# A change to a kernel

A Trainium2 kernel in Tile for eight cores. Each change is traced through the code before it is run; then its result is given, and at the end why.

## The inputs

From the reference program:

~~~python
kernel_name = 'mk_prb_d2_jaxref_r8_cc65b2'
~~~

The reference program's inputs, by name, type and shape, before any split over the cores:

~~~text
L0_attn_x: bfloat16 [16, 512, 128]
L0_attn_Wq: bfloat16 [128, 128]
L0_attn_Wk: bfloat16 [128, 128]
L0_attn_Wv: bfloat16 [128, 128]
L0_attn_Wo: bfloat16 [128, 128]
L0_attn_biases: bfloat16 [16, 65]
L0_attn_tau: bfloat16 [16]
L0_ffn_w_gate: bfloat16 [352, 128]
L0_ffn_w_up: bfloat16 [352, 128]
L0_ffn_w_down: bfloat16 [128, 352]
L1_attn_w_qkv: bfloat16 [128, 384]
L1_attn_w_out: bfloat16 [128, 128]
L1_ffn_gate_w: bfloat16 [4, 128]
L1_ffn_eg: bfloat16 [4, 344, 128]
L1_ffn_eu: bfloat16 [4, 344, 128]
L1_ffn_ed: bfloat16 [4, 128, 344]
L1_ffn_sg: bfloat16 [344, 128]
L1_ffn_su: bfloat16 [344, 128]
L1_ffn_sd: bfloat16 [128, 344]
~~~

## The kernel

This version passes the check below.

~~~python
import numpy as np
import ml_dtypes
import concourse.bass as bass
import concourse.tile as tile
from concourse import mybir
F32 = mybir.dt.float32
BF = mybir.dt.bfloat16
I32 = mybir.dt.int32
ACT = mybir.ActivationFunctionType
OP = mybir.AluOpType
AX = mybir.AxisListType
SEG = {0: 0, 1: 512, 3: 896, 2: 1024}
ONE = {"h0", "kz1", "rp", "w32", "hq", "z1", "ex1", "wq", "x1b", "x0b", "o1", "ob", "sg0"}
NEG = -1.0e30
def input_shard_spec():
    return {"L0_attn_x": (("core_a", "core_b", "hbm"), None, None)}
def _consts():
    p = np.arange(128)
    ident = np.eye(128, dtype=np.float32)
    rot = np.zeros((128, 128), np.float32)
    for o in range(128):
        h, d = divmod(o, 8)
        if d < 4:
            rot[h * 8 + d + 4, o] = -1.0
        else:
            rot[h * 8 + d - 4, o] = 1.0
    rev = ident[:, ::-1]
    amask = (p[:, None] <= p[None, :]).astype(np.float32)
    kvm = (p[:, None] // 8 == (np.arange(144) // 9)[None, :]).astype(np.float32)
    cs = np.zeros((128, 4, 2, 4, 4), np.float32)
    for j in range(4):
        for lb in range(4):
            cs[:, j, 0, lb, :] = -1.0 if j <= lb else 0.0
            cs[:, j, 1, lb, :] = 0.0 if j <= lb else 1.0
    ones = np.ones((128, 16), np.float32)
    cbf = np.concatenate([ident, rot, rev, amask, kvm, cs.reshape(128, 128), ones], 1)
    S = 8.0 ** -0.25
    invf = 1.0 / 10000.0 ** (np.arange(4) / 4.0)
    ang = np.arange(512)[None, :] * invf[p % 4][:, None]
    cos, sin = np.cos(ang) * S, np.sin(ang) * S
    kz = ((p[:, None] // 8) % 4 == np.arange(4)[None, :]).astype(np.float32)
    irow = 1.0 / (128.0 * np.arange(4)[None, :] + p[:, None] + 1.0)
    nvm = np.zeros((128, 4, 128), np.float32)
    for s in range(2):
        for lb in range(4):
            for r in range(4):
                nvm[s * 16 + lb * 4 + r, lb, 32 * r:32 * r + 32] = 1.0
    cf = np.concatenate([cos, sin, nvm.reshape(128, 512), kz, irow], 1)
    return cbf.astype(ml_dtypes.bfloat16), cf.astype(np.float32)
def kernel(tc, ins, outs):
    from contextlib import ExitStack
    nc = tc.nc
    out = outs[0]
    V, G, A, T = nc.vector, nc.gpsimd, nc.scalar, nc.tensor
    stack = ExitStack()
    with stack:
        cp = stack.enter_context(tc.tile_pool(name="cp", bufs=1))
        wk = stack.enter_context(tc.tile_pool(name="wk", bufs=2))
        ep = stack.enter_context(tc.tile_pool(name="ep", bufs=4))
        am = stack.enter_context(tc.tile_pool(name="am", bufs=4))
        qp = stack.enter_context(tc.tile_pool(name="qp", bufs=1))
        dr = stack.enter_context(tc.tile_pool(name="dr", bufs=2, space=bass.MemoryType.DRAM))
        pS = stack.enter_context(tc.tile_pool(name="pS", bufs=2, space=bass.MemoryType.PSUM))
        pO = stack.enter_context(tc.tile_pool(name="pO", bufs=1, space=bass.MemoryType.PSUM))
        pM = stack.enter_context(tc.tile_pool(name="pM", bufs=3, space=bass.MemoryType.PSUM))
        uid = [0]
        def ct(shape, dt, nm):
            uid[0] += 1
            return cp.tile(shape, dt, name=f"{nm}_{uid[0]}")
        def wt(shape, dt, nm):
            return wk.tile(shape, dt, name=nm, bufs=1 if nm in ONE else 2)
        def mt(shape=(128, 512), dt=F32):
            return pM.tile(list(shape), dt, name="m")
        def mm(o, l, r, start, stop=False):
            return T.matmul(o, l, r, start=start, stop=stop, skip_group_check=True)
        cbf_np, cf_np = _consts()
        cbf_d = nc.inline_tensor(cbf_np, name="cbf")
        cf_d = nc.inline_tensor(cf_np, name="cf")
        cbf = ct([128, cbf_np.shape[1]], BF, "cbf")
        cf = ct([128, cf_np.shape[1]], F32, "cf")
        x_d = ins["L0_attn_x"]
        xs = []
        for b in range(2):
            t = ct([128, 4, 128], BF, "x")
            nc.sync.dma_start(out=t[:], in_=x_d[b].rearrange("(p t) d -> p t d", t=4))
            xs.append(t)
        nc.scalar.dma_start(out=cbf[:], in_=cbf_d[:, :])
        o_ = 0
        ident, rot, rev = cbf[:, 0:128], cbf[:, 128:256], cbf[:, 256:384]
        amask = cbf[:, 384:512]
        kvmask = cbf[:, 512:656]
        csel = cbf[:, 656:784].rearrange("p (j m) -> p j m", j=4)
        ones = cbf[:, 784:800]
        cossin = cf[:, 0:1024].rearrange("p (s l) -> p s l", s=2)
        nvmask = cf[:, 1024:1536].rearrange("p (b m) -> p b m", b=4)
        kzm = cf[:, 1536:1540]
        irow = cf[:, 1540:1544]
        def load(nm, shape, ap, eng):
            t = ct(shape, BF, nm)
            eng.dma_start(out=t[:], in_=ap)
            return t
        wqkvo = ct([128, 4, 128], BF, "wqkvo")
        for i, nm in enumerate("qkvo"):
            (nc.sync if i % 2 else nc.scalar).dma_start(out=wqkvo[:, i, :], in_=ins["L0_attn_W" + nm][:, :])
        nc.sync.dma_start(out=cf[:], in_=cf_d[:, :])
        prow = ct([16, 320], BF, "prow")
        G.memset(prow[:, 0:127], NEG)
        G.memset(prow[:, 192:320], 0.0)
        nc.gpsimd.dma_start(out=prow[:, 127:192], in_=ins["L0_attn_biases"][:, :])
        prow_d = dr.tile([16, 320], BF, name="prow_d")
        nc.gpsimd.dma_start(out=prow_d[:], in_=prow[:])
        toep = ct([128, 16, 192], BF, "toep")
        nc.gpsimd.dma_start(out=toep[:], in_=bass.AP(prow_d[:].tensor, prow_d[:].offset, [[1, 128], [320, 16], [1, 192]]))
        tau = ct([128, 16], BF, "tau")
        nc.gpsimd.dma_start(out=tau[:], in_=ins["L0_attn_tau"][:].unsqueeze(0).broadcast_to((128, 16)))
        def load_rows(nm, w, n, alloc=ct):
            t = alloc([128, 3, 128], BF, nm)
            nfull = n // 128
            nc.sync.dma_start(out=t[:, 0:nfull, :], in_=w[0:nfull * 128, :].rearrange("(c p) k -> p c k", p=128))
            nc.scalar.dma_start(out=t[0:n - nfull * 128, nfull, :], in_=w[nfull * 128:n, :])
            return t
        wn = ct([128, 1120], BF, "wn")
        G.memset(wn[96:128, 864:1120], 0.0)
        nc.scalar.dma_start(out=wn[:, 0:352], in_=ins["L0_ffn_w_down"][:, :])
        for i, nm in enumerate(("gate", "up")):
            w = ins["L0_ffn_w_" + nm]
            nc.sync.dma_start(out=wn[:, 352 + 256 * i:608 + 256 * i].rearrange("p (c k) -> p c k", c=2), in_=w[0:256, :].rearrange("(c p) k -> p c k", p=128))
            nc.scalar.dma_start(out=wn[0:96, 864 + 128 * i:992 + 128 * i], in_=w[256:352, :])
        wqkv1 = load("wqkv1", [128, 384], ins["L1_attn_w_qkv"][:, :], nc.sync)
        wout1 = load("wout1", [128, 128], ins["L1_attn_w_out"][:, :], nc.scalar)
        gw_n = load("gw", [4, 128], ins["L1_ffn_gate_w"][:, :], nc.sync)
        eps_t = ct([128, 4], F32, "eps")
        G.memset(eps_t[:], 1e-5)
        mhalf = ct([128, 4], F32, "mh")
        G.memset(mhalf[:], -0.5)
        def layernorm(src, b, nm, want_f32=True):
            st = wt([128, 4, 6], F32, "st")
            mv = wt([128, 4, 2], F32, "mv")
            for i in range(4):
                V.bn_stats(out=st[:, i, :], in_=src[:, i, :])
            for i in range(4):
                V.bn_aggr(out=mv[:, i, :], in_=st[:, i, :])
            rs = wt([128, 4], F32, "rs")
            G.tensor_tensor(out=rs[:], in0=mv[:, :, 1], in1=eps_t[:], op=OP.add)
            G.tensor_tensor(out=rs[:], in0=rs[:], in1=mhalf[:], op=OP.pow)
            xb = wt([128, 4, 128], BF, nm + "b")
            if want_f32:
                xf = wt([128, 4, 128], F32, nm + "f")
                for i in range(4):
                    V.tensor_scalar(out=xf[:, i, :], in0=src[:, i, :], scalar1=mv[:, i, 0:1], scalar2=rs[:, i:i + 1], op0=OP.subtract, op1=OP.mult)
                A.activation(out=xb[:], in_=xf[:], func=ACT.Copy)
            else:
                xf = None
                for i in range(4):
                    V.tensor_scalar(out=xb[:, i, :], in0=src[:, i, :], scalar1=mv[:, i, 0:1], scalar2=rs[:, i:i + 1], op0=OP.subtract, op1=OP.mult)
            return xf, xb
        def transpose4(src, nm, eng):
            ps = mt([128, 4, 128], BF)
            for i in range(4):
                T.transpose(ps[:, i, :], src[:, i, :], ident)
            dst = wt([128, 512], BF, nm)
            o = dst[:].rearrange("q (p t) -> q t p", t=4)
            if eng == "A":
                A.activation(out=o, in_=ps[:], func=ACT.Copy)
            else:
                V.tensor_copy(out=o, in_=ps[:])
            return dst
        def evict(eng, o, i):
            if eng == "A":
                return A.activation(out=o, in_=i, func=ACT.Copy)
            return V.tensor_copy(out=o, in_=i)
        wT = ct([128, 6, 128], BF, "wT")
        ps = mt()
        mm(ps[:, 0:256], wqkvo[:, 0, :], cbf[:, 0:256], True)
        mm(ps[:, 256:512], wqkvo[:, 1, :], cbf[:, 0:256], False, True)
        evict("A", wT[:, 0:4, :], ps[:].rearrange("p (a b) -> p a b", a=4))
        ps = mt()
        mm(ps[:, 0:128], wqkvo[:, 2, :], ident, True)
        mm(ps[:, 128:256], wqkvo[:, 3, :], ident, False, True)
        evict("A", wT[:, 4:6, :], ps[:, 0:256].rearrange("p (a b) -> p a b", a=2))
        ctab = ct([128, 4, 2, 4, 4], F32, "ctab")
        tauv = tau[:].rearrange("p (r g) -> p g r", g=4)
        for lb in range(4):
            V.tensor_scalar(out=ctab[:, :, 0, lb, :], in0=tauv, scalar1=-1.0, scalar2=irow[:, lb:lb + 1], op0=OP.mult, op1=OP.mult)
            V.tensor_scalar(out=ctab[:, :, 1, lb, :], in0=tauv, scalar1=0.0, scalar2=irow[:, lb:lb + 1], op0=OP.max, op1=OP.mult)
        def rope(lhs0, lhs1, rhs):
            ps = pS.tile([128, 2, 512], F32, name="s")
            mm(ps[:, 0, :], lhs0, rhs, True, True)
            mm(ps[:, 1, :], lhs1, rhs, True, True)
            m = wt([128, 2, 512], F32, "rp")
            V.tensor_tensor(out=m[:], in0=ps[:], in1=cossin, op=OP.mult)
            return m
        def kspread(kb, nm):
            kz = wt([128, 4, 512], BF, nm)
            for g in range(4):
                V.tensor_scalar(out=kz[:, g, :], in0=kb[:], scalar1=kzm[:, g:g + 1], scalar2=None, op0=OP.mult)
            return kz
        def front(b):
            xf, xb = layernorm(xs[b], b, "x0")
            xT = transpose4(xb, "x0T", "A")
            m = rope(wT[:, 0, :], wT[:, 1, :], xT[:])
            qb = wt([128, 512], BF, "qb")
            G.tensor_tensor(out=qb[:], in0=m[:, 0, :], in1=m[:, 1, :], op=OP.add)
            m = rope(wT[:, 2, :], wT[:, 3, :], xT[:])
            kb = wt([128, 512], BF, "kb")
            G.tensor_tensor(out=kb[:], in0=m[:, 0, :], in1=m[:, 1, :], op=OP.add)
            kz = kspread(kb, "kz")
            ps = mt([128, 4, 128])
            for j in range(4):
                mm(ps[:, j, :], xT[:, 128 * j:128 * j + 128], wT[:, 4, :], j == 0, j == 3)
            v = wt([128, 4, 128], BF, "v")
            evict("A", v[:], ps[:])
            ps = mt([128, 128])
            for j in range(4):
                mm(ps[0:32, :], csel[:, j, :], v[:, j, :], j == 0, j == 3)
            nv = wt([32, 4, 128], BF, "nv")
            V.tensor_tensor(out=nv[:], in0=ps[0:32, :].unsqueeze(1).broadcast_to((32, 4, 128)), in1=nvmask[0:32], op=OP.mult)
            return xf, qb, kz, v, nv
        def quant(src, n, dst, npart=128, half=False):
            nb = n // 16
            s3 = src.rearrange("p (a c) -> p a c", c=16)
            mx = wt([128, 96], F32, "qmx")
            sc = wt([128, 96], F32, "qsc")
            rc = wt([128, 96], F32, "qrc")
            V.tensor_reduce(out=mx[0:npart, 0:nb], in_=s3, axis=AX.X, op=OP.max, apply_absolute_value=True)
            V.tensor_scalar(out=sc[0:npart, 0:nb], in0=mx[0:npart, 0:nb], scalar1=float((1.0 + 2.0 ** -22) / 6.0), scalar2=1e-12, op0=OP.mult, op1=OP.max)
            V.reciprocal(out=rc[0:npart, 0:nb], in_=sc[0:npart, 0:nb])
            B = qp.tile([128, 1408], F32, name="qB")
            xn_, B_ = src, B[0:npart, 0:n]
            bc = lambda t: t[0:npart, 0:nb].unsqueeze(2).broadcast_to((npart, nb, 16))
            G.tensor_tensor(out=xn_.rearrange("p (a c) -> p a c", c=16), in0=s3, in1=bc(rc), op=OP.mult)
            V.tensor_scalar(out=B_.bitcast(I32), in0=xn_.bitcast(I32), scalar1=0x7F800000, scalar2=0x00400000, op0=OP.bitwise_and, op1=OP.bitwise_or)
            V.tensor_scalar(out=B_, in0=B_, scalar1=1.5, scalar2=float(2 ** 22), op0=OP.max, op1=OP.mult)
            V.tensor_tensor(out=xn_, in0=xn_, in1=B_, op=OP.add)
            V.tensor_tensor(out=xn_, in0=xn_, in1=B_, op=OP.subtract)
            G.tensor_tensor(out=dst.rearrange("p (a c) -> p a c", c=16), in0=xn_.rearrange("p (a c) -> p a c", c=16), in1=bc(sc), op=OP.mult)
        fr = [front(0)]
        w32 = wt([128, 1120], F32, "w32")
        A.activation(out=w32[:], in_=wn[:], func=ACT.Copy)
        wq = wt([128, 1120], BF, "wq")
        quant(w32[:], 1120, wq[:])
        gu = []
        for i in range(2):
            ps = mt([128, 512], BF)
            for c in range(3):
                m = min(128, 352 - 128 * c)
                o_ = 352 + 256 * i + 128 * c if c < 2 else 864 + 128 * i
                T.transpose(ps[:, 128 * c:128 * c + m], wq[0:m, o_:o_ + 128], ident[0:m, 0:m])
            t = ct([128, 352], BF, "wguT")
            evict("A", t[:], ps[:, 0:352])
            gu.append(t)
        wgT, wuT = gu
        ps = mt([128, 512], BF)
        for c in range(3):
            m = min(128, 352 - 128 * c)
            T.transpose(ps[0:m, 128 * c:128 * c + 128], wq[:, 128 * c:128 * c + m], ident)
        wdT = ct([128, 3, 128], BF, "wdT")
        evict("A", wdT[:, 0:2, :], ps[:, 0:256].rearrange("p (a b) -> p a b", a=2))
        evict("A", wdT[0:96, 2, :], ps[0:96, 256:384])
        def ffn0(b, xf):
            xq = wt([128, 4, 128], BF, "xq")
            quant(xf[:].rearrange("p a k -> p (a k)"), 512, xq[:].rearrange("p a k -> p (a k)"))
            ps = mt([128, 4, 128], BF)
            for i in range(4):
                T.transpose(ps[:, i, :], xq[:, i, :], ident)
            xqT = wt([128, 4, 128], BF, "xqT")
            evict("A", xqT[:], ps[:])
            h = wt([128, 4, 352], F32, "h0")
            for i in range(4):
                ps = pS.tile([128, 2, 512], F32, name="s")
                mm(ps[:, 0, 0:352], xqT[:, i, :], wgT[:], True, True)
                mm(ps[:, 1, 0:352], xqT[:, i, :], wuT[:], True, True)
                sg = wt([128, 352], F32, "sg0")
                A.activation(out=sg[:], in_=ps[:, 0, 0:352], func=ACT.Silu)
                V.tensor_tensor(out=h[:, i, :], in0=sg[:], in1=ps[:, 1, 0:352], op=OP.mult)
            hq = wt([128, 4, 352], BF, "hq")
            quant(h[:].rearrange("p a k -> p (a k)"), 1408, hq[:].rearrange("p a k -> p (a k)"))
            hT = ct([128, 4, 3, 128], BF, "hT")
            for i in range(4):
                ps = mt([128, 512], BF)
                for c in range(3):
                    m = min(128, 352 - 128 * c)
                    T.transpose(ps[0:m, 128 * c:128 * c + 128], hq[:, i, 128 * c:128 * c + m], ident)
                evict("A" if i % 2 else "V", hT[:, i, 0:2, :], ps[:, 0:256].rearrange("p (a b) -> p a b", a=2))
                evict("A" if i % 2 else "V", hT[0:96, i, 2, :], ps[0:96, 256:384])
            return hT
        hTs = [ffn0(0, fr[0][0])]
        fr.append(front(1))
        hTs.append(ffn0(1, fr[1][0]))
        def attn0(b):
            xf, qb, kz, v, nv = fr[b]
            O = pO.tile([128, 4, 128], F32, name="o")
            zr = wt([128, 4, 16], F32, "zr")
            first = [True]
            def omm(o, l, r):
                mm(o, l, r, first[0], False)
                first[0] = False
            for g in range(4):
                E = ep.tile([128, 4, 1280], BF, name="E")
                for r0 in (0, 2):
                    def s_mm(ps, i, col, j, start):
                        r = r0 + i
                        n = 512 - 128 * j
                        mm(ps[:, i, col:col + n], kz[32 * r:32 * r + 32, g, 128 * j:128 * j + 128], qb[32 * r:32 * r + 32, 128 * j:512], start)
                    def b_mm(ps, i, col, j):
                        n = min(192, 512 - 128 * j)
                        mm(ps[:, i, col:col + n], rev, toep[:, 4 * (r0 + i) + g, 0:n], False, True)
                    ps = pS.tile([128, 2, 512], F32, name="s")
                    for i in range(2):
                        s_mm(ps, i, 0, 0, True)
                    for i in range(2):
                        b_mm(ps, i, 0, 0)
                    A.activation(out=E[:, r0:r0 + 2, 0:512], in_=ps[:], func=ACT.Exp)
                    ps = pS.tile([128, 2, 512], F32, name="s")
                    for i in range(2):
                        s_mm(ps, i, 0, 1, True)
                    for i in range(2):
                        s_mm(ps, i, 384, 3, False)
                    for i in range(2):
                        b_mm(ps, i, 0, 1)
                        b_mm(ps, i, 384, 3)
                    A.activation(out=E[:, r0:r0 + 2, 512:1024], in_=ps[:], func=ACT.Exp)
                    ps = pS.tile([128, 2, 512], F32, name="s")
                    for i in range(2):
                        s_mm(ps, i, 0, 2, True)
                    for i in range(2):
                        b_mm(ps, i, 0, 2)
                    A.activation(out=E[:, r0:r0 + 2, 1024:1280], in_=ps[:, :, 0:256], func=ACT.Exp)
                def eblk(r, j, lb):
                    c = SEG[j] + 128 * (lb - j)
                    return E[:, r, c:c + 128]
                z = mt([128, 16])
                st = True
                for lb in range(4):
                    for r in range(4):
                        for j in range(lb + 1):
                            mm(z[:, 4 * lb + r:4 * lb + r + 1], eblk(r, j, lb), ones[:, 0:1], st)
                            st = False
                tt = wt([128, 2, 16], BF, "tt")
                V.tensor_tensor(out=tt[:], in0=z[:].unsqueeze(1).broadcast_to((128, 2, 16)), in1=ctab[:, g].rearrange("p s a b -> p s (a b)"), op=OP.mult)
                V.reciprocal(out=zr[:].rearrange("p a (r g) -> p g a r", g=4)[:, g], in_=z[:].rearrange("p (a r) -> p a r", a=4))
                tp = mt([128, 128], BF)
                T.transpose(tp[0:32, :], tt[:].rearrange("p a b -> p (a b)"), ident)
                tT = wt([32, 128], BF, "tT")
                V.tensor_copy(out=tT[:], in_=tp[0:32, :])
                td = dr.tile([16, 128], BF, name="td")
                nc.sync.dma_start(out=td[:], in_=tT[0:16, :])
                tb = wt([128, 16, 128], BF, "tb")
                nc.sync.dma_start(out=tb[:], in_=td[:].unsqueeze(0).broadcast_to((128, 16, 128)))
                tbv = tb[:].rearrange("p (a r) l -> p r a l", r=4)
                for j in range(4):
                    n = 4 - j
                    e = E[:, :, SEG[j]:SEG[j] + 128 * n].rearrange("p r (a l) -> p r a l", a=n)
                    V.tensor_tensor(out=e, in0=e, in1=tbv[:, :, j:4, :], op=OP.max)
                for lb in range(4):
                    for r in range(4):
                        h = 4 * r + g
                        for j in range(lb + 1):
                            omm(O[:, lb, 8 * h:8 * h + 8], eblk(r, j, lb), v[:, j, 8 * h:8 * h + 8])
                    omm(O[:, lb, :].rearrange("p (r g d) -> p r g d", r=4, g=4)[:, :, g, :], tT[:],
                        nv[:, lb, :].rearrange("p (r g d) -> p r g d", r=4, g=4)[:, :, g, :])
            ob = wt([128, 4, 128], BF, "ob")
            V.tensor_tensor(out=ob[:].rearrange("p a (h d) -> p (a h) d", d=8), in0=O[:].rearrange("p a (h d) -> p (a h) d", d=8),
                            in1=zr[:].rearrange("p a h -> p (a h)").unsqueeze(2).broadcast_to((128, 64, 8)), op=OP.mult)
            ps = mt([128, 512], BF)
            for lb in range(4):
                T.transpose(ps[:, 128 * lb:128 * lb + 128], ob[:, lb, :], ident)
            oT = wt([128, 512], BF, "oT")
            evict("V", oT[:], ps[:])
            oTv = oT[:].rearrange("q (p t) -> q t p", t=4)
            acc = mt([128, 4, 128])
            hT = hTs[b]
            for i in range(4):
                mm(acc[:, i, :], oTv[:, i, :], wT[:, 5, :], i == 0)
                mm(acc[:, i, :], hT[:, i, 0, :], wdT[:, 0, :], False)
                mm(acc[:, i, :], hT[:, i, 1, :], wdT[:, 1, :], False)
                mm(acc[:, i, :], hT[0:96, i, 2, :], wdT[0:96, 2, :], False, True)
            x1 = ct([128, 4, 128], F32, "x1")
            V.tensor_tensor(out=x1[:], in0=acc[:], in1=xs[b][:], op=OP.add)
            return x1
        def prep_expert(e):
            gn = load_rows("eg", ins["L1_ffn_eg"][e] if e < 4 else ins["L1_ffn_sg"], 344, wt)
            un = load_rows("eu", ins["L1_ffn_eu"][e] if e < 4 else ins["L1_ffn_su"], 344, wt)
            dn = wt([128, 344], BF, "ed")
            nc.sync.dma_start(out=dn[:], in_=(ins["L1_ffn_ed"][e] if e < 4 else ins["L1_ffn_sd"])[:, :])
            res = []
            for src in (gn, un):
                ps = mt([128, 512], BF)
                for c in range(3):
                    m = min(128, 344 - 128 * c)
                    T.transpose(ps[:, 128 * c:128 * c + m], src[0:m, c, :], ident[0:m, 0:m])
                t = ct([128, 344], BF, "eT")
                evict("A", t[:], ps[:, 0:344])
                res.append(t)
            ps = mt([128, 512], BF)
            for c in range(3):
                m = min(128, 344 - 128 * c)
                T.transpose(ps[0:m, 128 * c:128 * c + 128], dn[:, 128 * c:128 * c + m], ident)
            t = ct([128, 3, 128], BF, "edT")
            evict("V", t[:, 0:2, :], ps[:, 0:256].rearrange("p (a b) -> p a b", a=2))
            evict("V", t[0:88, 2, :], ps[0:88, 256:384])
            res.append(t)
            return res
        wrot1 = ct([128, 2, 128], BF, "wrot1")
        for i in range(2):
            sv = wqkv1[:, 128 * i:128 * i + 128].rearrange("p (h s d) -> p h s d", s=2, d=4)
            dv = wrot1[:, i, :].rearrange("p (h s d) -> p h s d", s=2, d=4)
            V.tensor_scalar(out=dv[:, :, 0, :], in0=sv[:, :, 1, :], scalar1=-1.0, scalar2=None, op0=OP.mult)
            V.tensor_copy(out=dv[:, :, 1, :], in_=sv[:, :, 0, :])
        ps = mt([128, 512], BF)
        T.transpose(ps[:, 0:4], gw_n[:], ident[0:4, 0:4])
        gwT = ct([128, 4], BF, "gwT")
        V.tensor_copy(out=gwT[:], in_=ps[:, 0:4])
        tri = ct([128, 4, 4], F32, "tri")
        G.memset(tri[:], 0.0)
        for i in range(1, 4):
            G.memset(tri[:, i, 0:i], 1.0)
        def l1_front(b, x1):
            _, xb = layernorm(x1, b, "x1", want_f32=False)
            xT = transpose4(xb, "x1T", "A")
            qk = []
            for i in range(2):
                m = rope(wqkv1[:, 128 * i:128 * i + 128], wrot1[:, i, :], xT[:])
                z = wt([128, 512], F32, "z1")
                G.tensor_tensor(out=z[:], in0=m[:, 0, :], in1=m[:, 1, :], op=OP.add)
                ex = wt([128, 512], F32, "ex1")
                A.activation(out=ex[:], in_=z[:], func=ACT.Exp)
                V.tensor_scalar(out=ex[:], in0=ex[:], scalar1=1.0, scalar2=None, op0=OP.min)
                o = wt([128, 512], BF, f"qk1_{i}")
                V.scalar_tensor_tensor(out=o[:], in0=z[:], scalar=1.0, in1=ex[:], op0=OP.add, op1=OP.max)
                qk.append(o)
            q1, k1 = qk
            kz = kspread(k1, "kz")
            v1 = wt([128, 4, 16, 9], BF, "v1")
            G.memset(v1[:, :, :, 8:9], 1.0)
            ps = mt([128, 4, 128])
            for j in range(4):
                mm(ps[:, j, :], xT[:, 128 * j:128 * j + 128], wqkv1[:, 256:384], j == 0, j == 3)
            evict("A", v1[:, :, :, 0:8], ps[:].rearrange("p a (h d) -> p a h d", d=8))
            ps = mt([128, 4, 128], BF)
            for j in range(4):
                T.transpose(ps[:, j, :], k1[:, 128 * j:128 * j + 128], ident)
            kt = wt([128, 4, 128], BF, "kt")
            evict("A", kt[:], ps[:])
            ps = mt([128, 3, 144])
            for c in range(3):
                for cc in range(c + 1):
                    mm(ps[:, c, :], kt[:, cc, :], v1[:, cc].rearrange("p h d -> p (h d)"), c == 0)
            kv = wt([128, 3, 144], BF, "kv")
            V.tensor_tensor(out=kv[:], in0=ps[:], in1=kvmask.unsqueeze(1).broadcast_to((128, 3, 144)), op=OP.mult)
            o1 = wt([128, 4, 128], BF, "o1")
            O = pS.tile([128, 2, 512], F32, name="s")
            for c in range(1, 4):
                bank, col = c // 2, (c % 2) * 144
                mm(O[:, bank, col:col + 144], q1[:, 128 * c:128 * c + 128], kv[:, c - 1, :], c != 3)
            for g in range(4):
                for r0 in (0, 2):
                    Am = am.tile([128, 2, 512], BF, name="Am")
                    for i in range(2):
                        r = r0 + i
                        ps = mt([128, 512])
                        for c in range(4):
                            mm(ps[:, 128 * c:128 * c + 128], kz[32 * r:32 * r + 32, g, 128 * c:128 * c + 128],
                               q1[32 * r:32 * r + 32, 128 * c:128 * c + 128], c == 0, c == 3)
                        V.tensor_tensor(out=Am[:, i, :].rearrange("p (c l) -> p c l", c=4), in0=ps[:].rearrange("p (c l) -> p c l", c=4),
                                        in1=amask.unsqueeze(1).broadcast_to((128, 4, 128)), op=OP.mult)
                    for i in range(2):
                        h = 4 * (r0 + i) + g
                        for c in range(4):
                            bank, col = c // 2, (c % 2) * 144
                            mm(O[:, bank, col + 9 * h:col + 9 * h + 9], Am[:, i, 128 * c:128 * c + 128], v1[:, c, h, :], False)
            Ov = O[:, :, 0:288].rearrange("p a (h d) -> p a h d", d=9)
            dn = wt([128, 2, 32], F32, "dn")
            V.tensor_scalar(out=dn[:], in0=Ov[:, :, :, 8], scalar1=1e-6, scalar2=None, op0=OP.max)
            V.reciprocal(out=dn[:], in_=dn[:])
            for a in range(2):
                V.tensor_tensor(out=o1[:, 2 * a:2 * a + 2, :].rearrange("p a (h d) -> p (a h) d", d=8), in0=Ov[:, a, :, 0:8],
                                in1=dn[:, a, :].unsqueeze(2).broadcast_to((128, 32, 8)), op=OP.mult)
            ps = mt([128, 512], BF)
            for c in range(4):
                T.transpose(ps[:, 128 * c:128 * c + 128], o1[:, c, :], ident)
            oT = wt([128, 512], BF, "o1T")
            evict("V", oT[:], ps[:])
            xTv = xT[:].rearrange("q (p t) -> q t p", t=4)
            lg = mt([128, 4, 4])
            for i in range(4):
                mm(lg[:, i, :], xTv[:, i, :], gwT[:], i == 0, i == 3)
            l = wt([128, 4, 4], F32, "lg")
            V.tensor_copy(out=l[:], in_=lg[:])
            li = l[:].unsqueeze(3).broadcast_to((128, 4, 4, 4))
            lj = l[:].unsqueeze(2).broadcast_to((128, 4, 4, 4))
            gt = wt([128, 4, 4, 4], F32, "gt")
            eq = wt([128, 4, 4, 4], F32, "eq")
            V.tensor_tensor(out=gt[:], in0=lj, in1=li, op=OP.is_gt)
            V.tensor_tensor(out=eq[:], in0=lj, in1=li, op=OP.is_equal)
            V.tensor_tensor(out=eq[:], in0=eq[:], in1=tri[:].unsqueeze(1).broadcast_to((128, 4, 4, 4)), op=OP.mult)
            V.tensor_tensor(out=gt[:], in0=gt[:], in1=eq[:], op=OP.add)
            rk = wt([128, 4, 4], F32, "rk")
            V.tensor_reduce(out=rk[:], in_=gt[:], axis=AX.X, op=OP.add)
            V.tensor_scalar(out=rk[:], in0=rk[:], scalar1=1.5, scalar2=None, op0=OP.is_lt)
            mx = wt([128, 4], F32, "lmx")
            V.tensor_reduce(out=mx[:], in_=l[:], axis=AX.X, op=OP.max)
            V.tensor_tensor(out=l[:], in0=l[:], in1=mx[:].unsqueeze(2).broadcast_to((128, 4, 4)), op=OP.subtract)
            A.activation(out=l[:], in_=l[:], func=ACT.Exp)
            zs = wt([128, 4], F32, "lzs")
            V.tensor_reduce(out=zs[:], in_=l[:], axis=AX.X, op=OP.add)
            V.tensor_tensor(out=l[:], in0=l[:], in1=rk[:], op=OP.mult)
            ds = wt([128, 4], F32, "lds")
            V.tensor_reduce(out=ds[:], in_=l[:], axis=AX.X, op=OP.add)
            V.scalar_tensor_tensor(out=ds[:], in0=zs[:], scalar=1e-20, in1=ds[:], op0=OP.mult, op1=OP.add)
            V.reciprocal(out=ds[:], in_=ds[:])
            comb = wt([128, 4, 4], F32, "comb")
            V.tensor_tensor(out=comb[:], in0=l[:], in1=ds[:].unsqueeze(2).broadcast_to((128, 4, 4)), op=OP.mult)
            return xT, oT, comb
        def moe(b, x1, xT, oT, comb):
            y = wt([128, 4, 128], F32, "y")
            for e in (4, 0, 1, 2, 3):
                gT, uT, dT = ew[e]
                hs = wt([128, 3, 512], BF, "hs")
                for c in range(3):
                    m = min(128, 344 - 128 * c)
                    ps = pS.tile([128, 2, 512], F32, name="s")
                    mm(ps[0:m, 0, :], gT[:, 128 * c:128 * c + m], xT[:], True, True)
                    mm(ps[0:m, 1, :], uT[:, 128 * c:128 * c + m], xT[:], True, True)
                    sg = wt([128, 512], BF, "sg1")
                    A.activation(out=sg[0:m], in_=ps[0:m, 0, :], func=ACT.Silu)
                    V.tensor_tensor(out=hs[0:m, c, :], in0=sg[0:m], in1=ps[0:m, 1, :], op=OP.mult)
                acc = mt([128, 4, 128])
                hv = hs[:].rearrange("q c (p t) -> q c t p", t=4)
                st = True
                for i in range(4):
                    if e == 4:
                        mm(acc[:, i, :], oT[:].rearrange("q (p t) -> q t p", t=4)[:, i, :], wout1[:], st)
                        st = False
                    for c in range(3):
                        m = min(128, 344 - 128 * c)
                        mm(acc[:, i, :], hv[0:m, c, i, :], dT[0:m, c, :], st)
                        st = False
                if e == 4:
                    V.tensor_tensor(out=y[:], in0=acc[:], in1=x1[:], op=OP.add)
                else:
                    dst = y
                    if e == 3:
                        dst = wt([128, 4, 128], BF, "yo")
                    for i in range(4):
                        V.scalar_tensor_tensor(out=dst[:, i, :], in0=acc[:, i, :], scalar=comb[:, i, e:e + 1], in1=y[:, i, :], op0=OP.mult, op1=OP.add)
            ev = ep.tile([128, 8, 512], BF, name="E")
            with tc.collective(replica_groups=[list(range(8))], shared_outs=[ev[:]], sems=1) as cc:
                inc = cc.remote_dma_broadcast_einops(ev[:], dst[:].rearrange("p t d -> p (t d)"), remote_sem=cc.sems[0], repeat="R p f -> S p R f")
                cc.wait_inc(cc.sems[0], inc, acquire=[ev[:]])
            ov = out[:, :, :].rearrange("(r b) (p t) d -> b p r (t d)", b=2, t=4)
            nc.sync.dma_start(out=ov[b], in_=ev[:])
        x1s = [attn0(0)]
        ew = {e: prep_expert(e) for e in range(5)}
        x1s.append(attn0(1))
        f1 = [l1_front(0, x1s[0])]
        f1.append(l1_front(1, x1s[1]))
        for b in range(2):
            moe(b, x1s[b], *f1[b])
~~~

## The check

Each version is built for the chip and then run in the instruction-level simulator with its race detector on. The run must end, and the outputs must be finite and agree with the reference within bounds. A version can fail by a data race, a semaphore race, a deadlock, NaN or inf, wrong values, a read of memory that it has not written, or a refusal by the build. The simulator fills memory that was never written with NaN and refuses most reads of bytes that still belong to an earlier tile. Tile gives a tile its slot at its first write; tiles of one tag take their slots in the order in which the code first writes them, while other ready work may be reordered; a deadlock over slots is found when the kernel is built. The race detector takes semaphore waits and drains, with what follows from them, as order. Queue order serves between TensorE's matmuls and transposes, except in the row-tile case below; on another engine it does not order a compute instruction's write after an earlier compute instruction's read, whatever the distance. It also counts as data races, when nothing orders them, two engines on one PSUM bank and 32-partition quadrant, reads included; two matmuls from different row tiles of one tiling mode into one bank and quadrant; and two Pool instructions in which different Q7 cores both read or both write the same 16 partitions, the cores being counted from each operand's start partition. A wait on an engine's compute instruction covers its earlier compute instructions. Most reads of SBUF or PSUM bytes last written under another tensor's name are refused, padding included.

## Change 1, to the kernel above

~~~diff
--- before.py
+++ after.py
@@ -10,7 +10,7 @@
 OP = mybir.AluOpType
 AX = mybir.AxisListType
 SEG = {0: 0, 1: 512, 3: 896, 2: 1024}
-ONE = {"h0", "kz1", "rp", "w32", "hq", "z1", "ex1", "wq", "x1b", "x0b", "o1", "ob", "sg0"}
+ONE = {"kz1", "rp", "w32", "hq", "z1", "ex1", "wq", "x1b", "x0b", "o1", "ob"}
 NEG = -1.0e30
 def input_shard_spec():
     return {"L0_attn_x": (("core_a", "core_b", "hbm"), None, None)}
@@ -25,7 +25,8 @@
         else:
             rot[h * 8 + d - 4, o] = 1.0
     rev = ident[:, ::-1]
-    amask = (p[:, None] <= p[None, :]).astype(np.float32)
+    amask = np.concatenate([((p % 64)[:, None] <= np.arange(64)[None, :]).astype(np.float32),
+                            np.where((p % 64)[:, None] <= np.arange(64)[None, :], 0.0, NEG)], 1)
     kvm = (p[:, None] // 8 == (np.arange(144) // 9)[None, :]).astype(np.float32)
     cs = np.zeros((128, 4, 2, 4, 4), np.float32)
     for j in range(4):
@@ -68,7 +69,7 @@
             uid[0] += 1
             return cp.tile(shape, dt, name=f"{nm}_{uid[0]}")
         def wt(shape, dt, nm):
-            return wk.tile(shape, dt, name=nm, bufs=1 if nm in ONE else 2)
+            return wk.tile(shape, dt, name=nm, bufs=1 if nm in ONE else (3 if nm == "tb" else 2))
         def mt(shape=(128, 512), dt=F32):
             return pM.tile(list(shape), dt, name="m")
         def mm(o, l, r, start, stop=False):
@@ -87,7 +88,8 @@
         nc.scalar.dma_start(out=cbf[:], in_=cbf_d[:, :])
         o_ = 0
         ident, rot, rev = cbf[:, 0:128], cbf[:, 128:256], cbf[:, 256:384]
-        amask = cbf[:, 384:512]
+        amask = cbf[:, 384:448]
+        amneg = cbf[:, 448:512]
         kvmask = cbf[:, 512:656]
         csel = cbf[:, 656:784].rearrange("p (j m) -> p j m", j=4)
         ones = cbf[:, 784:800]
@@ -143,16 +145,15 @@
             rs = wt([128, 4], F32, "rs")
             G.tensor_tensor(out=rs[:], in0=mv[:, :, 1], in1=eps_t[:], op=OP.add)
             G.tensor_tensor(out=rs[:], in0=rs[:], in1=mhalf[:], op=OP.pow)
+            nb = wt([128, 4], F32, "nb")
+            V.scalar_tensor_tensor(out=nb[:], in0=mv[:, :, 0], scalar=-1.0, in1=rs[:], op0=OP.mult, op1=OP.mult)
             xb = wt([128, 4, 128], BF, nm + "b")
+            xf = wt([128, 4, 128], F32, nm + "f") if want_f32 else None
+            dst = xf if want_f32 else xb
+            for i in range(4):
+                A.activation(out=dst[:, i, :], in_=src[:, i, :], func=ACT.Identity, scale=rs[:, i:i + 1], bias=nb[:, i:i + 1])
             if want_f32:
-                xf = wt([128, 4, 128], F32, nm + "f")
-                for i in range(4):
-                    V.tensor_scalar(out=xf[:, i, :], in0=src[:, i, :], scalar1=mv[:, i, 0:1], scalar2=rs[:, i:i + 1], op0=OP.subtract, op1=OP.mult)
                 A.activation(out=xb[:], in_=xf[:], func=ACT.Copy)
-            else:
-                xf = None
-                for i in range(4):
-                    V.tensor_scalar(out=xb[:, i, :], in0=src[:, i, :], scalar1=mv[:, i, 0:1], scalar2=rs[:, i:i + 1], op0=OP.subtract, op1=OP.mult)
             return xf, xb
         def transpose4(src, nm, eng):
             ps = mt([128, 4, 128], BF)
@@ -190,10 +191,13 @@
             m = wt([128, 2, 512], F32, "rp")
             V.tensor_tensor(out=m[:], in0=ps[:], in1=cossin, op=OP.mult)
             return m
-        def kspread(kb, nm):
+        def kspread(kb, nm, eng="G"):
             kz = wt([128, 4, 512], BF, nm)
             for g in range(4):
-                V.tensor_scalar(out=kz[:, g, :], in0=kb[:], scalar1=kzm[:, g:g + 1], scalar2=None, op0=OP.mult)
+                if eng == "V":
+                    V.tensor_scalar(out=kz[:, g, :], in0=kb[:], scalar1=kzm[:, g:g + 1], scalar2=None, op0=OP.mult)
+                else:
+                    G.tensor_tensor(out=kz[:, g, :], in0=kb[:], in1=kzm[:, g:g + 1].broadcast_to((128, 512)), op=OP.mult)
             return kz
         def front(b):
             xf, xb = layernorm(xs[b], b, "x0")
@@ -204,7 +208,7 @@
             m = rope(wT[:, 2, :], wT[:, 3, :], xT[:])
             kb = wt([128, 512], BF, "kb")
             G.tensor_tensor(out=kb[:], in0=m[:, 0, :], in1=m[:, 1, :], op=OP.add)
-            kz = kspread(kb, "kz")
+            kz = kspread(kb, "kz", "G" if b else "V")
             ps = mt([128, 4, 128])
             for j in range(4):
                 mm(ps[:, j, :], xT[:, 128 * j:128 * j + 128], wT[:, 4, :], j == 0, j == 3)
@@ -216,7 +220,7 @@
             nv = wt([32, 4, 128], BF, "nv")
             V.tensor_tensor(out=nv[:], in0=ps[0:32, :].unsqueeze(1).broadcast_to((32, 4, 128)), in1=nvmask[0:32], op=OP.mult)
             return xf, qb, kz, v, nv
-        def quant(src, n, dst, npart=128, half=False):
+        def quant(src, n, dst, npart=128, sub_pool=False):
             nb = n // 16
             s3 = src.rearrange("p (a c) -> p a c", c=16)
             mx = wt([128, 96], F32, "qmx")
@@ -232,7 +236,7 @@
             V.tensor_scalar(out=B_.bitcast(I32), in0=xn_.bitcast(I32), scalar1=0x7F800000, scalar2=0x00400000, op0=OP.bitwise_and, op1=OP.bitwise_or)
             V.tensor_scalar(out=B_, in0=B_, scalar1=1.5, scalar2=float(2 ** 22), op0=OP.max, op1=OP.mult)
             V.tensor_tensor(out=xn_, in0=xn_, in1=B_, op=OP.add)
-            V.tensor_tensor(out=xn_, in0=xn_, in1=B_, op=OP.subtract)
+            (G if sub_pool else V).tensor_tensor(out=xn_, in0=xn_, in1=B_, op=OP.subtract)
             G.tensor_tensor(out=dst.rearrange("p (a c) -> p a c", c=16), in0=xn_.rearrange("p (a c) -> p a c", c=16), in1=bc(sc), op=OP.mult)
         fr = [front(0)]
         w32 = wt([128, 1120], F32, "w32")
@@ -271,10 +275,12 @@
                 mm(ps[:, 0, 0:352], xqT[:, i, :], wgT[:], True, True)
                 mm(ps[:, 1, 0:352], xqT[:, i, :], wuT[:], True, True)
                 sg = wt([128, 352], F32, "sg0")
-                A.activation(out=sg[:], in_=ps[:, 0, 0:352], func=ACT.Silu)
+                sil0.append(A.activation(out=sg[:], in_=ps[:, 0, 0:352], func=ACT.Silu))
                 V.tensor_tensor(out=h[:, i, :], in0=sg[:], in1=ps[:, 1, 0:352], op=OP.mult)
+            return h
+        def ffn0b(b, h):
             hq = wt([128, 4, 352], BF, "hq")
-            quant(h[:].rearrange("p a k -> p (a k)"), 1408, hq[:].rearrange("p a k -> p (a k)"))
+            quant(h[:].rearrange("p a k -> p (a k)"), 1408, hq[:].rearrange("p a k -> p (a k)"), sub_pool=True)
             hT = ct([128, 4, 3, 128], BF, "hT")
             for i in range(4):
                 ps = mt([128, 512], BF)
@@ -284,9 +290,20 @@
                 evict("A" if i % 2 else "V", hT[:, i, 0:2, :], ps[:, 0:256].rearrange("p (a b) -> p a b", a=2))
                 evict("A" if i % 2 else "V", hT[0:96, i, 2, :], ps[0:96, 256:384])
             return hT
-        hTs = [ffn0(0, fr[0][0])]
+        sil0 = []
+        exps = []
+        hs0 = [ffn0(0, fr[0][0])]
         fr.append(front(1))
-        hTs.append(ffn0(1, fr[1][0]))
+        hs0.append(ffn0(1, fr[1][0]))
+        hTs = []
+        def order(ins, names):
+            for n in names:
+                tc.add_manual_dep(ins.ins, n.ins.name, mybir.DependencyInfo(mybir.DependencyClass.NoSync, mybir.DependencyReason.DATA), reason="act table order")
+        def exp_(**kw):
+            i = A.activation(func=ACT.Exp, **kw)
+            order(i, sil0[-1:])
+            exps.append(i)
+            return i
         def attn0(b):
             xf, qb, kz, v, nv = fr[b]
             O = pO.tile([128, 4, 128], F32, name="o")
@@ -310,7 +327,7 @@
                         s_mm(ps, i, 0, 0, True)
                     for i in range(2):
                         b_mm(ps, i, 0, 0)
-                    A.activation(out=E[:, r0:r0 + 2, 0:512], in_=ps[:], func=ACT.Exp)
+                    exp_(out=E[:, r0:r0 + 2, 0:512], in_=ps[:])
                     ps = pS.tile([128, 2, 512], F32, name="s")
                     for i in range(2):
                         s_mm(ps, i, 0, 1, True)
@@ -319,13 +336,13 @@
                     for i in range(2):
                         b_mm(ps, i, 0, 1)
                         b_mm(ps, i, 384, 3)
-                    A.activation(out=E[:, r0:r0 + 2, 512:1024], in_=ps[:], func=ACT.Exp)
+                    exp_(out=E[:, r0:r0 + 2, 512:1024], in_=ps[:])
                     ps = pS.tile([128, 2, 512], F32, name="s")
                     for i in range(2):
                         s_mm(ps, i, 0, 2, True)
                     for i in range(2):
                         b_mm(ps, i, 0, 2)
-                    A.activation(out=E[:, r0:r0 + 2, 1024:1280], in_=ps[:, :, 0:256], func=ACT.Exp)
+                    exp_(out=E[:, r0:r0 + 2, 1024:1280], in_=ps[:, :, 0:256])
                 def eblk(r, j, lb):
                     c = SEG[j] + 128 * (lb - j)
                     return E[:, r, c:c + 128]
@@ -359,6 +376,7 @@
                             omm(O[:, lb, 8 * h:8 * h + 8], eblk(r, j, lb), v[:, j, 8 * h:8 * h + 8])
                     omm(O[:, lb, :].rearrange("p (r g d) -> p r g d", r=4, g=4)[:, :, g, :], tT[:],
                         nv[:, lb, :].rearrange("p (r g d) -> p r g d", r=4, g=4)[:, :, g, :])
+            hTs.append(ffn0b(b, hs0[b]))
             ob = wt([128, 4, 128], BF, "ob")
             V.tensor_tensor(out=ob[:].rearrange("p a (h d) -> p (a h) d", d=8), in0=O[:].rearrange("p a (h d) -> p (a h) d", d=8),
                             in1=zr[:].rearrange("p a h -> p (a h)").unsqueeze(2).broadcast_to((128, 64, 8)), op=OP.mult)
@@ -424,7 +442,7 @@
                 z = wt([128, 512], F32, "z1")
                 G.tensor_tensor(out=z[:], in0=m[:, 0, :], in1=m[:, 1, :], op=OP.add)
                 ex = wt([128, 512], F32, "ex1")
-                A.activation(out=ex[:], in_=z[:], func=ACT.Exp)
+                exp_(out=ex[:], in_=z[:])
                 V.tensor_scalar(out=ex[:], in0=ex[:], scalar1=1.0, scalar2=None, op0=OP.min)
                 o = wt([128, 512], BF, f"qk1_{i}")
                 V.scalar_tensor_tensor(out=o[:], in0=z[:], scalar=1.0, in1=ex[:], op0=OP.add, op1=OP.max)
@@ -442,40 +460,67 @@
                 T.transpose(ps[:, j, :], k1[:, 128 * j:128 * j + 128], ident)
             kt = wt([128, 4, 128], BF, "kt")
             evict("A", kt[:], ps[:])
+            v1f = v1[:].rearrange("p j h d -> p j (h d)")
+            def state(o, c, start):
+                nf = (c + 1) // 2
+                for cc in range(nf):
+                    mm(o, kt[:, cc, :], v1f[:, cc, :], start and cc == 0)
+                if c % 2 == 0:
+                    mm(o, kt[0:64, nf, :], v1f[0:64, nf, :], start and nf == 0)
+            kv = wt([128, 7, 144], BF, "kv")
             ps = mt([128, 3, 144])
             for c in range(3):
-                for cc in range(c + 1):
-                    mm(ps[:, c, :], kt[:, cc, :], v1[:, cc].rearrange("p h d -> p (h d)"), c == 0)
-            kv = wt([128, 3, 144], BF, "kv")
-            V.tensor_tensor(out=kv[:], in0=ps[:], in1=kvmask.unsqueeze(1).broadcast_to((128, 3, 144)), op=OP.mult)
+                state(ps[:, c, :], c, c == 0)
+            V.tensor_tensor(out=kv[:, 0:3, :], in0=ps[:], in1=kvmask.unsqueeze(1).broadcast_to((128, 3, 144)), op=OP.mult)
+            ps = pS.tile([128, 2, 512], F32, name="s")
+            for c in range(4):
+                state(ps[:, c // 2, 144 * (c % 2):144 * (c % 2) + 144], 3 + c, c % 2 == 0)
+            for i in range(2):
+                V.tensor_tensor(out=kv[:, 3 + 2 * i:5 + 2 * i, :], in0=ps[:, i, 0:288].rearrange("p (c n) -> p c n", c=2),
+                                in1=kvmask.unsqueeze(1).broadcast_to((128, 2, 144)), op=OP.mult)
             o1 = wt([128, 4, 128], BF, "o1")
-            O = pS.tile([128, 2, 512], F32, name="s")
-            for c in range(1, 4):
-                bank, col = c // 2, (c % 2) * 144
-                mm(O[:, bank, col:col + 144], q1[:, 128 * c:128 * c + 128], kv[:, c - 1, :], c != 3)
-            for g in range(4):
+            for a in range(2):
+                O = mt([128, 2, 144])
+                st = [True, True]
+                def omm(par, o, l, r):
+                    mm(o, l, r, st[par])
+                    st[par] = False
+                for c in range(4 * a, 4 * a + 4):
+                    if c:
+                        par, jj = c % 2, (c // 2) % 2
+                        omm(par, O[64 * par:64 * par + 64, jj, :], q1[:, 64 * c:64 * c + 64], kv[:, c - 1, :])
                 for r0 in (0, 2):
-                    Am = am.tile([128, 2, 512], BF, name="Am")
+                    ps = pS.tile([128, 2, 4, 2, 64], F32, name="s")
+                    relu = r0 == 2
                     for i in range(2):
                         r = r0 + i
-                        ps = mt([128, 512])
-                        for c in range(4):
-                            mm(ps[:, 128 * c:128 * c + 128], kz[32 * r:32 * r + 32, g, 128 * c:128 * c + 128],
-                               q1[32 * r:32 * r + 32, 128 * c:128 * c + 128], c == 0, c == 3)
-                        V.tensor_tensor(out=Am[:, i, :].rearrange("p (c l) -> p c l", c=4), in0=ps[:].rearrange("p (c l) -> p c l", c=4),
-                                        in1=amask.unsqueeze(1).broadcast_to((128, 4, 128)), op=OP.mult)
-                    for i in range(2):
-                        h = 4 * (r0 + i) + g
-                        for c in range(4):
-                            bank, col = c // 2, (c % 2) * 144
-                            mm(O[:, bank, col + 9 * h:col + 9 * h + 9], Am[:, i, 128 * c:128 * c + 128], v1[:, c, h, :], False)
-            Ov = O[:, :, 0:288].rearrange("p a (h d) -> p a h d", d=9)
-            dn = wt([128, 2, 32], F32, "dn")
-            V.tensor_scalar(out=dn[:], in0=Ov[:, :, :, 8], scalar1=1e-6, scalar2=None, op0=OP.max)
-            V.reciprocal(out=dn[:], in_=dn[:])
-            for a in range(2):
-                V.tensor_tensor(out=o1[:, 2 * a:2 * a + 2, :].rearrange("p a (h d) -> p (a h) d", d=8), in0=Ov[:, a, :, 0:8],
-                                in1=dn[:, a, :].unsqueeze(2).broadcast_to((128, 32, 8)), op=OP.mult)
+                        for g in range(4):
+                            for jj in range(2):
+                                for par in range(2):
+                                    c = 4 * a + 2 * jj + par
+                                    mm(ps[64 * par:64 * par + 64, i, g, jj, :], kz[32 * r:32 * r + 32, g, 64 * c:64 * c + 64],
+                                       q1[32 * r:32 * r + 32, 64 * c:64 * c + 64], g == 0 and jj == 0)
+                        if relu:
+                            mm(ps[:, i].rearrange("p g j l -> p (g j) l"), ident, amneg.unsqueeze(1).broadcast_to((128, 8, 64)), False)
+                    Am = am.tile([128, 2, 4, 2, 64], BF, name="Am")
+                    if relu:
+                        A.activation(out=Am[:], in_=ps[:], func=ACT.Relu)
+                    else:
+                        V.tensor_tensor(out=Am[:].rearrange("p i g j l -> p (i g j) l"), in0=ps[:].rearrange("p i g j l -> p (i g j) l"),
+                                        in1=amask.unsqueeze(1).broadcast_to((128, 16, 64)), op=OP.mult)
+                    for i in range(2):
+                        for g in range(4):
+                            h = 4 * (r0 + i) + g
+                            for jj in range(2):
+                                for par in range(2):
+                                    P = slice(64 * par, 64 * par + 64)
+                                    omm(par, O[P, jj, 9 * h:9 * h + 9], Am[P, i, g, jj, :], v1[P, 2 * a + jj, h, :])
+                Ov = O[:].rearrange("p j (h d) -> p (j h) d", d=9)
+                dn = wt([128, 32], F32, "dn")
+                V.tensor_scalar(out=dn[:], in0=Ov[:, :, 8], scalar1=1e-6, scalar2=None, op0=OP.max)
+                V.reciprocal(out=dn[:], in_=dn[:])
+                V.tensor_tensor(out=o1[:, 2 * a:2 * a + 2, :].rearrange("p j (h d) -> p (j h) d", d=8), in0=Ov[:, :, 0:8],
+                                in1=dn[:].unsqueeze(2).broadcast_to((128, 32, 8)), op=OP.mult)
             ps = mt([128, 512], BF)
             for c in range(4):
                 T.transpose(ps[:, 128 * c:128 * c + 128], o1[:, c, :], ident)
@@ -501,7 +546,7 @@
             mx = wt([128, 4], F32, "lmx")
             V.tensor_reduce(out=mx[:], in_=l[:], axis=AX.X, op=OP.max)
             V.tensor_tensor(out=l[:], in0=l[:], in1=mx[:].unsqueeze(2).broadcast_to((128, 4, 4)), op=OP.subtract)
-            A.activation(out=l[:], in_=l[:], func=ACT.Exp)
+            exp_(out=l[:], in_=l[:])
             zs = wt([128, 4], F32, "lzs")
             V.tensor_reduce(out=zs[:], in_=l[:], axis=AX.X, op=OP.add)
             V.tensor_tensor(out=l[:], in0=l[:], in1=rk[:], op=OP.mult)
@@ -523,8 +568,13 @@
                     mm(ps[0:m, 0, :], gT[:, 128 * c:128 * c + m], xT[:], True, True)
                     mm(ps[0:m, 1, :], uT[:, 128 * c:128 * c + m], xT[:], True, True)
                     sg = wt([128, 512], BF, "sg1")
-                    A.activation(out=sg[0:m], in_=ps[0:m, 0, :], func=ACT.Silu)
-                    V.tensor_tensor(out=hs[0:m, c, :], in0=sg[0:m], in1=ps[0:m, 1, :], op=OP.mult)
+                    order(A.activation(out=sg[0:m], in_=ps[0:m, 0, :], func=ACT.Silu), exps[-1:])
+                    if c == 0 and e in (4, 0, 1):
+                        ub = wt([128, 512], BF, "ub")
+                        A.activation(out=ub[0:m], in_=ps[0:m, 1, :], func=ACT.Copy)
+                        G.tensor_tensor(out=hs[0:m, c, :], in0=sg[0:m], in1=ub[0:m], op=OP.mult)
+                    else:
+                        V.tensor_tensor(out=hs[0:m, c, :], in0=sg[0:m], in1=ps[0:m, 1, :], op=OP.mult)
                 acc = mt([128, 4, 128])
                 hv = hs[:].rearrange("q c (p t) -> q c t p", t=4)
                 st = True
@@ -551,9 +601,9 @@
             ov = out[:, :, :].rearrange("(r b) (p t) d -> b p r (t d)", b=2, t=4)
             nc.sync.dma_start(out=ov[b], in_=ev[:])
         x1s = [attn0(0)]
-        ew = {e: prep_expert(e) for e in range(5)}
         x1s.append(attn0(1))
         f1 = [l1_front(0, x1s[0])]
+        ew = {e: prep_expert(e) for e in (4, 0, 1, 2, 3)}
         f1.append(l1_front(1, x1s[1]))
         for b in range(2):
             moe(b, x1s[b], *f1[b])
~~~

### Trace

1. The diff, hunk by hunk.
- `ONE` drops `h0` and `sg0` (`kz1` stays): both tags go from 1 to 2 slots in `wk`.
- `amask` becomes a 64-wide mask plus a 64-wide `NEG` table, still 128 columns of `cbf`.
- `tb` goes to 3 slots.
- `layernorm` gains tag `nb`, and ScalarE does the normalisation.
- `kspread` can run on GpSimd.
- `quant` may subtract on GpSimd.
- `ffn0` is split. `h` is held in `hs0`, and `ffn0b` runs inside `attn0`.
- `order`/`exp_` add NoSync edges.
- `l1_front` goes to 64-token chunks, with `kv` [128,7,144], `O` in `pM`, scores in `pS` and a Relu path.
- `moe` adds `ub` and a GpSimd multiply.
- `prep_expert` moves later.

2. Masks. For p=70, l=6, `(p % 64)` is 6, so the mask is 1 and `amneg` is 0. For l=5 they are 0 and -1e30. Is `amneg` legal to add? `mm(..., ident, amneg...broadcast_to((128, 8, 64)), False)` streams 512 finite bf16 columns into one bank, so Relu gives 0. The kept scores are products of `max(z+1, min(exp z,1))`, which is never negative, so Relu leaves them unchanged. Closed.

3. Normalisation. `nb = -mean*rs` and `Identity(scale=rs, bias=nb)` give (x-mean)*rs. The Trainium skill's ScalarE page allows scale and bias as per-partition pointers. `rs` and `nb` are written before they are read. Closed.

4. GpSimd operands. `G.tensor_tensor(out=kz[:, g, :], in0=kb[:], in1=kzm...)` is all SBUF and starts at partition 0, as does the subtract in `quant`. `ub` exists because GpSimd has no PSUM port: ScalarE copies `ps[0:m, 1, :]` first, and c=0 gives m=128. Both inputs are written before the multiply. Closed.

5. The FFN split. `hs0` holds h for b=0 and b=1 until `ffn0b` in `attn0(0)` and `attn0(1)`. With one slot, the second h would wait for a quant traced later. With `h0` at 2 slots, both first writes find a slot. `hTs.append` runs at b=0 then b=1, before `hT = hTs[b]`. Does `ffn0b` need `O`, which is still open in `pO`? It uses only `pM` tiles, each freed by an evict. Closed.

6. Order edges. Every `exp_` is traced after both `ffn0` calls, so `sil0[-1]` is the eighth Silu and precedes all Exps. In `moe`, `exps[-1]` is the last Exp of `l1_front(1)`, traced earlier. All edges run forward in trace order, so they close no cycle with the data dependencies.

7. `state` by hand.
- c=0: nf=0, so one matmul of `kt[0:64,0]` with start True.
- c=1: nf=1, block 0 whole, no start.
- c=2: block 0 plus half of block 1.
- c=6: blocks 0..2 plus half of block 3.
These are sums through chunk c. The first tile takes 3*144*4 = 1728 B of one 2 KiB bank, with one clear. The second starts at c=0 (bank 0) and c=2 (bank 1), and fills `kv[:, 3:7]`. K=64 always uses rows 0-63, so no second row tile of that mode exists.

8. Scores. For a=1, r0=2, i=1, r=3: chunk c = 4+2jj+par, output at partitions 64*par, bank i. `start` holds once per bank and half (g=0, jj=0). Per the Trainium skill's PSUM page the clear covers the quadrants written, so par=1 does not clear par=0. Each bank of a tile sees one 32-row tile, then at most the 128-row `ident` matmul. A tile of 2*4*2*64 fp32 is 4 KiB, two banks, as before.

9. Accumulator `O`. For a=0, c=0 is skipped. c=1 starts quadrants 2-3, and c=2 starts quadrants 0-1 at jj=1. The intra matmul of chunk 0 (jj=0, par=0) then finds clear bits and overwrites. h = 4(r0+i)+g covers all 16 heads, so every column is written. For a=1, c=4 and c=5 start the halves. `v1[P, 2a+jj]` is chunk 4a+2jj+par. The K=64 tiles at rows 0 and 64 write different quadrants. PSUM remains 4+1+3 banks, and `O` holds one `pM` slot while the scores use `pS`. Closed.

10. SBUF space, in bytes per partition. Growth: `h0` 5632, `tb` 4096, `kv` 2*(2016-864) = 2304, `ub` 2048, `sg0` 1408, `nb` 64 (padded), `dn` -256; together 15,296. This is large enough for a full sum.

11. `cp`: cbf 1600, cf 6176, x 2048, wqkvo 1024, prow 640, toep 6144, tau 32, wn 2240, wqkv1 768, wout1 256, gw 256, eps and mh 64, wT 1536, ctab 512, wguT 1408, wdT 768, hT 6144, x1 4096, eT 7040 (padded), edT 3840, wrot1 512, gwT and tri 96. Sum 47,200.

12. `wk` after the change.
- Layernorm and front: st/mv/rs/nb 384; x0b and x1b 2048; x0f 4096; x0T and x1T 4096; rp 4096; kz 8192; qb/kb/v/nv 8192.
- Quant and FFN: qmx/qsc/qrc 2304; w32 4480; wq 2240; xq and xqT 4096; h0 11,264; sg0 2816; hq 2816.
- Attention 0: zr/tt/tT 1152; tb 12,288; ob 1024; oT 2048.
- Experts: eg/eu/ed 4480.
- Layer 1: z1 and ex1 4096; qk1 4096; v1 2304; kt 2048; kv 4032; o1 1024; dn 256; o1T 2048; the router tags about 1600.
- MoE: y 4096; hs 6144; sg1, ub and yo 6144.
Sum about 120,000.

13. Other pools: `ep` 4*10,240 = 40,960; `am` 4*2048 = 8192; `qp` 5632. Total about 47,200+120,000+54,784 = 221,984. The Trainium skill's SBUF page gives 224 KiB active and about 208 KiB (212,992) usable after the 16 KiB descriptor scratch. The total is about 8,990 over. The old kernel sums to about 206,690, which fits. Could rounding account for it? The padding in the sum is a few hundred bytes. Could slots of different tags overlap? The pools stay open to the end of the kernel, and each tag has its own slots, so nothing shares space.

14. Weighing. Indices, flags, operands and ordering close in steps 2 to 9. The one open place is space: the second `h0` slot, third `tb` slot, wider `kv` and new `ub` push the pools past the usable SBUF, and this is met at build on every schedule. Some doubt remains because the limit is stated as approximate and the total stays below the physical 229,376. The forecast is a build refusal for lack of space.

Verdict before the run: the build refuses it (chance of passing: 42 in 100).

### Result

The version was refused by the build.

~~~text
ValueError: Not enough space for pool "am" with 8 kb per partition, max_allocated=0 in MemoryType.SB. There was 4.5625 kb per partition left
Pool allocated at kernel.py:70
~~~

## Trying a fix

Step 13 found it: `am` needs 8 KiB and 4.5625 remain; `qp`, opened later, likely adds 5.5. The repair must free 9,152 bytes. Tiles dead before their successors can share slots: `w32` with `h0`, `wq` with `hq`, `y` with `x0f`, keeping the change's buffering.

~~~diff
--- before.py
+++ after.py
@@ -240,7 +240,7 @@
             G.tensor_tensor(out=dst.rearrange("p (a c) -> p a c", c=16), in0=xn_.rearrange("p (a c) -> p a c", c=16), in1=bc(sc), op=OP.mult)
         fr = [front(0)]
-        w32 = wt([128, 1120], F32, "w32")
+        w32 = wt([128, 1120], F32, "h0")
         A.activation(out=w32[:], in_=wn[:], func=ACT.Copy)
-        wq = wt([128, 1120], BF, "wq")
+        wq = wt([128, 1120], BF, "hq")
         quant(w32[:], 1120, wq[:])
         gu = []
@@ -559,5 +559,5 @@
             return xT, oT, comb
         def moe(b, x1, xT, oT, comb):
-            y = wt([128, 4, 128], F32, "y")
+            y = wt([128, 4, 128], F32, "x0f")
             for e in (4, 0, 1, 2, 3):
                 gT, uT, dT = ew[e]
~~~

The shared tags save 4480 + 2240 + 4096 = 10,816 bytes against 9,152, leaving 1,664. Each slot waits only for uses traced earlier: the second `h` for the quant of `w32`, `hq` for the weight transposes, `y` for the FFN quant. Every successor is fully written before it is read, so no cycle or stale read arises. The main risk is a second fault in the new attention or ordering code that the refusal hid; the space total is fairly sure. Chance of passing: 77 in 100.

The patched version passed the check.

The pass confirms that the three shared tags bring the pools within space and that nothing else in the change fails the check; the patched version was not run on a chip. The patch cures the fault. It gives up a little overlap: `hq` now waits for the weight transposes. The hunks were run only together. `x1b` could likewise share `x0b`.

## Why change 1 failed

The rule is the one that step 13 takes from the Trainium skill's SBUF page: the DMA-descriptor scratch comes off the active size, and the pools must fit in what remains. Pools that stay open together add up, and without `offset=` each tag keeps its own slots even when its tiles are dead. Before the change nothing but slack protected these lines: about 6,140 bytes, the growth of 15,296 that step 10 counts less the 9,152 that are missing.

On a chip. The build refuses this version, so no program exists and nothing reaches a chip.

The trace in hindsight. The forecast was right, and by the real cause. Steps 10 to 13 decided it: their sum exceeds the usable space by 8,992 bytes, within 160 of the 9,152 that the message implies once `qp` is added.

Step 14 held some doubt because the limit is called approximate and the total stays below 229,376. The refusal settles that: physical size is not the limit that counts. The closures of steps 2 to 9 were not run in the refused version; the pass of the patched version agrees with them.

To carry over. When a change raises slot counts, adds tags or widens tiles in a pool that stays open for the whole kernel, sum every pool in bytes per partition against the usable SBUF of about 208 KiB, not the 224 KiB that is active.
